# A change to a kernel

A Trainium2 kernel in raw Bass. Each change is traced through the code before it is run; then its result is given, and at the end why.

## The inputs

The reference program's inputs, by name, type and shape:

~~~text
L0_attn_x: float32 [1, 4096, 256]
L0_attn_W_in: float32 [256, 800]
L0_attn_conv_k: float32 [4, 1, 288]
L0_attn_theta: float32 [1, 1, 32, 8, 8]
L0_attn_decay_slopes: float32 [28]
L0_attn_anchor_slopes: float32 [4]
L0_attn_score_scale: float32 [32]
L0_attn_W_re: float32 [8, 8]
L0_attn_W_im: float32 [8, 8]
L0_attn_norm_scale: float32 [16]
L0_attn_W_out: float32 [256, 256]
L0_ffn_w_router: float32 [8, 256]
L0_ffn_w1_stack: float32 [8, 256, 256]
L0_ffn_w2_stack: float32 [8, 256, 256]
L0_ffn_ws1: float32 [512, 256]
L0_ffn_ws2: float32 [256, 512]
~~~

## The kernel

This version passes the check below. Parts that the changes do not touch are left out, as marked.

~~~python
import math
from contextlib import ExitStack
import numpy as np
import concourse.bass as bass
from concourse import mybir
F32 = mybir.dt.float32
F32R = mybir.dt.float32r
I32 = mybir.dt.int32
U32 = mybir.dt.uint32
ALU = mybir.AluOpType
ACT = mybir.ActivationFunctionType
AX = mybir.AxisListType
P = 128
TOKENS, D = 4096, 256
TILES = TOKENS // P
CB = D // P
# ... lines 17 to 21 left out
GROUPS = TILES // GT
GN = GT * P
K, H, M, KQ, TAPS = 32, 8, 8, 4, 4
NDECAY = 28
KH = K * H
CH = K * H * M
HM = H * M
REP = K // KQ
QW = KQ * HM
MEM = KH + K
# ... lines 32 to 39 stand in the diff
MAGIC = 12582912.0
LOG2E = 1.0 / math.log(2.0)
LN2_HI = 0.693359375
LN2_LO = math.log(2.0) - LN2_HI
# ... lines 44 to 53 stand in the diff
    def leave(self, passes):
        assert self.n - self.start == self.per, (self.n - self.start, self.per)
# ... lines 56 to 65 stand in the diff
def build(nc, a):
    with ExitStack() as top:
        def sem(name):
            return top.enter_context(nc.semaphore(name))
        def sb(stack, name, shape, dt=F32):
            return stack.enter_context(nc.sbuf_tensor(name, shape, dt))
        k = {}
        k["x"] = sb(top, "x_all", [P, TILES * D])
        for part in ("hi", "lo"):
            k["w1" + part] = sb(top, "w1" + part, [P, CB * FALL], F32R)
            k["wr" + part] = sb(top, "wr" + part, [P, CB * E], F32R)
            k["wo" + part] = sb(top, "wo" + part, [P, CB * D], F32R)
            k["wc" + part] = sb(top, "wc" + part, [P, CB * TAPS * MEM], F32R)
            k["wq" + part] = sb(top, "wq" + part, [P, CB * 2 * QW], F32R)
        k["theta"] = sb(top, "theta_turns", [P, CH])
# ... lines 81 to 83 left out
        k["ones"] = sb(top, "ones", [P, P])
        k["ones2"] = sb(top, "ones2", [2, P], F32R)
        k["slope"] = sb(top, "neg_slope", [P, K])
        k["sscale"] = sb(top, "score_scale", [P, K])
        k["pos"] = sb(top, "pos_all", [P, TILES])
        k["dist"] = sb(top, "dist_all", [P, TILES])
        k["iota8"] = sb(top, "iota8", [P, E])
        k["st"] = sb(top, "bn_all", [P, TILES * 6])
        k["mean"] = sb(top, "mean_all", [P, TILES])
        k["rstd"] = sb(top, "rstd_all", [P, TILES])
# ... lines 94 to 100 stand in the diff
    def sem(name):
        taken.append(nc.alloc_semaphore(name=name))
        return taken[-1]
    part(sem)
    nc.clear_and_free_semaphores(taken)
    nc.all_engine_barrier()
def rsqrt_rows(ch, v, k, tmp):
    st = k["st"][:, :].rearrange("p (n s) -> p n s", s=6)
    var, t, y = tmp[:, 0:TILES], tmp[:, TILES:2 * TILES], k["rstd"][:, :]
    ch.link(v.tensor_tensor(t, st[:, :, 1], st[:, :, 4], ALU.subtract))
    ch.link(v.tensor_tensor(t, t, t, ALU.mult))
    ch.link(v.tensor_tensor(var, st[:, :, 2], st[:, :, 5], ALU.add))
    ch.link(v.tensor_scalar(var, var, 1.0 / D, EPS, ALU.mult, ALU.add))
    ch.link(v.scalar_tensor_tensor(var, t, 0.25, var, ALU.mult, ALU.add))
# ... lines 115 to 123 left out
def setup(nc, a, k, sem, sb):
    SW = 2560
    with ExitStack() as c:
# ... lines 127 to 131 left out
        zeros, zeroed, slots_zeroed = sb(c, "zeros", [P, 8 * D]), sem("zeroed"), sem("slots_zeroed")
        ipos = sb(c, "ipos", [P, TILES], I32)
        tmp = sb(c, "root_tmp", [P, 2 * TILES])
        weights_in = [sem(f"weights_in{i}") for i in range(3)]
        smalls_in, x_in = sem("smalls_in"), [sem(f"x_in{g}") for g in range(GROUPS)]
        hi_done, lo_done = sem("w_hi_done"), sem("w_lo_done")
        folded, sp_exp, consts, g_chain = sem("folded"), sem("sp_exp"), sem("consts"), sem("setup_pool_chain")
        v_chain, sp_in = sem("setup_dve_chain"), sem("softplus_in")
# ... lines 140 to 147 left out
        with nc.Block() as block:
            @block.sync
            def _(sp):
# ... lines 151 to 153 left out
                sp.wait_ge(zeroed, 1)
                zv = a["slots_x"].rearrange("(n p) d -> p n d", p=P)
                for i in range(SLOT_TILES // 8):
                    sp.dma_start(zv[:, 8 * i:8 * (i + 1), :], zeros[:, :].rearrange("p (n d) -> p n d", d=D)).then_inc(slots_zeroed, 16)
                for i, (n, src, _) in enumerate(loads):
                    if i >= 3:
                        sp.wait_ge(lo_done, i - 2)
                    sp.dma_start(stage[i % 3][:, 0:n].rearrange("p (c f) -> p c f", c=src.shape[1]),
                                 src).then_inc(weights_in[i % 3], 16)
                sp.wait_ge(lo_done, NL)
                winv = a["w_mem"].rearrange("(c p) f -> p c f", p=P)
                sp.dma_start(stage[0][:, 0:CB * MEM].rearrange("p (c f) -> p c f", c=CB), winv).then_inc(smalls_in, 16)
# ... lines 166 to 168 left out
                sp.wait_ge(slots_zeroed, 16 * (SLOT_TILES // 8))
            @block.gpsimd
            def _(g):
# ... lines 172 to 180 left out
                g.memset(k["ones2"][:, :].bitcast(F32), 1.0).then_inc(consts, 1)
                g.iota(ipos[:, :], pattern=[[P, TILES]], base=0, channel_multiplier=1).then_inc(consts, 1)
            @block.scalar
            def _(act):
                bc = lambda ap: ap.partition_broadcast(P)
                act.dma_start(convb[:, :], bc(a["conv_k"])).then_inc(smalls_in, 16)
                act.dma_start(k["theta"][:, :], bc(a["theta"])).then_inc(smalls_in, 16)
# ... lines 188 to 190 left out
                act.dma_start(small[:, 4 * H:4 * H + K], bc(a["slopes"])).then_inc(smalls_in, 16)
                act.dma_start(k["sscale"][:, :], bc(a["score_scale"])).then_inc(smalls_in, 16)
                for i, (n, _, (hi, lo)) in enumerate(loads):
                    act.wait_ge(weights_in[i % 3], 16 * (i // 3 + 1))
                    act.activation(hi, stage[i % 3][:, 0:n], ACT.Copy).then_inc(hi_done, 1)
# ... lines 196 to 198 left out
                for j in range(TAPS):
                    act.wait_ge(folded, j + 1)
                    act.activation(k["wchi"][:, :].rearrange("p (c j f) -> p c j f", c=CB, j=TAPS)[:, :, j, :],
                                   qstage[:, 0:CB * MEM].rearrange("p (c f) -> p c f", c=CB),
                                   ACT.Copy).then_inc(hi_done, 1)
                act.wait_ge(folded, TAPS + 1)
                act.activation(k["wqhi"][:, :], qstage[:, :], ACT.Copy).then_inc(hi_done, 1)
            @block.vector
            def _(v):
# ... lines 208 to 217 left out
                for i, (n, _, (hi, lo)) in enumerate(loads):
                    v.wait_ge(weights_in[i % 3], 16 * (i // 3 + 1))
                    v.wait_ge(hi_done, i + 1)
                    v.tensor_tensor(lo, stage[i % 3][:, 0:n], hi.bitcast(F32), ALU.subtract).then_inc(lo_done, 1)
                v.wait_ge(consts, 2)
                ch.link(v.tensor_copy(k["pos"][:, :], ipos[:, :]))
                ch.link(v.tensor_scalar(k["dist"][:, :], k["pos"][:, :], -1.0, float(TOKENS - 1), ALU.mult, ALU.add))
                v.wait_ge(smalls_in, 16 * 10)
                ch.link(v.tensor_scalar(k["theta"][:, :], k["theta"][:, :], 1.0 / (2.0 * math.pi), None, ALU.mult))
# ... lines 227 to 243 left out
                ch.link(v.tensor_scalar(k["slope"][:, :], q, -1.0, None, ALU.mult))
                wm = stage[0][:, 0:CB * MEM].rearrange("p (c f) -> p c f", c=CB)
                for j in range(TAPS):
# ... lines 247 to 253 left out
                    v.tensor_tensor(k["wclo"][:, :].rearrange("p (c j f) -> p c j f", c=CB, j=TAPS)[:, :, j, :],
                                    qstage[:, 0:CB * MEM].rearrange("p (c f) -> p c f", c=CB),
                                    k["wchi"][:, :].bitcast(F32).rearrange("p (c j f) -> p c j f", c=CB, j=TAPS)[:, :, j, :],
                                    ALU.subtract).then_inc(lo_done, 1)
                v.wait_ge(lo_done, NL + TAPS)
# ... lines 259 to 264 left out
                for cb in range(CB):
# ... lines 266 to 275 left out
                    last = v.tensor_tensor(q2, q2, t, ALU.add)
                    if cb < CB - 1:
                        ch.link(last)
                last.then_inc(folded, 1)
                v.wait_ge(folded, TAPS + 1)
                v.wait_ge(hi_done, NL + TAPS + 1)
                v.tensor_tensor(k["wqlo"][:, :], qstage[:, :], k["wqhi"][:, :].bitcast(F32),
                                ALU.subtract).then_inc(lo_done, 1)
def ffn(nc, a, k, sem, sb, ph, store):
    with ExitStack() as c:
# ... lines 286 to 289 left out
        route(nc, a, k, t, sem, sb, ph + "r_")
        shared(nc, a, k, t, sem, sb, ph + "s_", 0, scatter=True)
        experts(nc, a, k, t, sem, sb, ph + "e_")
        shared(nc, a, k, t, sem, sb, ph + "c_", GROUPS // 2, scatter=False)
        finish(nc, a, k, sem, sb, ph + "z_", store)
# ... lines 295 to 297 left out
def route(nc, a, k, t, sem, sb, ph):
    with ExitStack() as c:
        s = lambda n: sem(ph + n)
# ... lines 301 to 308 left out
        ge, den = (sb(c, ph + n, [P, TILES]) for n in ("ge", "den"))
        W = TILES * E
        oh = [sb(c, f"{ph}oh{j}", [P, W]) for j in range(TOP)]
        both, run, pos, one = (sb(c, ph + n, [P, W]) for n in ("both", "run", "pos", "one"))
# ... lines 313 to 317 left out
        psT = [c.enter_context(nc.psum_tensor(f"{ph}psT{i}", [P, GN], F32)) for i in range(CB)]
# ... lines 319 to 323 left out
        FU = FE // P
        with nc.Block() as block:
            @block.tensor
            def _(pe):
# ... lines 328 to 348 left out
                pe.matmul(psC[:, 0:W], k["ones"][:, :], both[:, :], start=True, stop=True).then_inc(ranks_ready, 1)
            @block.scalar
            def _(act):
                with act.Fori(0, GROUPS) as it:
                    for cb in range(CB):
                        act.wait_ge(xT_ready, it * CB + (cb + 1))
                        act.activation(xh[:, cb * GN:(cb + 1) * GN], psT[cb][:, :], ACT.Copy).then_inc(xh_ready, 1)
                act.wait_ge(gap_ready, 1)
                act.activation(ge[:, :], den[:, :], ACT.Exp).then_inc(exp_ready, 1)
# ... lines 358 to 439 left out
            def _(g):
                g.iota(tile_no[:, :], pattern=[[1, SLOT_TILES]], base=0, channel_multiplier=0).then_inc(iota_ready, 1)
                for u in range(UNITS):
                    cols = slice(u * FU * D, (u + 1) * FU * D)
# ... lines 444 to 456 left out
def shared(nc, a, k, t, sem, sb, ph, g0, scatter):
    HALF = GROUPS // 2
    ST = TILES // HALF
    FSB, F0 = FS // P, E * FE // P
    with ExitStack() as c:
# ... lines 462 to 466 left out
        rows = [sb(c, f"{ph}rows{i}", [P, D if scatter else TOP * D]) for i in range(ST)]
        slot_now = sb(c, ph + "slot_now", [P, ST * TOP], U32)
        idle = sb(c, ph + "idle", [1, ST + 4])
        psT = [c.enter_context(nc.psum_tensor(f"{ph}psT{i}", [P, GN], F32)) for i in range(CB)]
# ... lines 471 to 478 left out
        with nc.Block() as block:
# ... lines 480 to 527 left out
            def _(v):
                X = k["x"]
# ... lines 530 to 537 left out
                def fill(it, i):
                    normalise(v, k, it * ST + i, rows[i][:, :]).then_inc(rows_ready, 1)
# ... lines 540 to 544 left out
                def group(it, last):
                    for cb in range(CB):
                        v.wait_ge(xh_ready, it * CB + (cb + 1))
                        v.tensor_tensor(xl[:, cb * GN:(cb + 1) * GN], psT[cb][:, :],
                                        xh[:, cb * GN:(cb + 1) * GN].bitcast(F32), ALU.subtract).then_inc(xl_ready, 1)
                    for f in range(FSB + 1):
# ... lines 551 to 557 left out
                        if f:
                            v.wait_ge(hh_ready, it * FSB + f)
                            v.tensor_tensor(hl[f - 1][:, :], h[(f - 1) % 2][:, :], hh[f - 1][:, :].bitcast(F32),
                                            ALU.subtract).then_inc(hl_ready, 1)
# ... lines 562 to 564 left out
                    for q in range(2):
                        v.wait_ge(out_ready, 2 * it + (q + 1))
                        xs = X[:, bass.ds((g0 + it) * GT * D + q * 2 * D, 2 * D)]
                        v.scalar_tensor_tensor(xs, psO[q][:, :], 0.5, xs, ALU.mult, ALU.add).then_inc(out_added, 1)
# ... lines 569 to 576 left out
                    else:
                        for i in range(ST):
# ... lines 579 to 581 left out
                            for j in range(TOP):
                                v.scalar_tensor_tensor(xs, rows[i][:, j * D:(j + 1) * D], t["gate"][:, bass.ds(n + j * TILES, 1)],
                                                       xs, ALU.mult, ALU.add).then_inc(rows_ready, 1)
                                v.wait_ge(rows_ready, it * (ST * TOP) + (TOP * i + j + 1))
                            v.bn_stats(k["st"][:, bass.ds(n * 6, 6)], xs).then_inc(stats_done, 1)
# ... lines 587 to 593 left out
            def _(g):
# ... lines 595 to 599 left out
                with g.Fori(0, HALF) as it:
# ... lines 601 to 614 left out
                    g.tensor_tensor(idle[:, ST + 3:ST + 4], idle[:, 0:1], idle[:, 1:2], ALU.add).then_inc(slots_taken, 1)
def experts(nc, a, k, t, sem, sb, ph):
    PAIRS = SLOT_TILES // 2
    PW = 2 * D
    with ExitStack() as c:
        s = lambda n: sem(ph + n)
# ... lines 621 to 637 left out
        def ahead(n, by):
            return not isinstance(n, int) or 0 <= n + by < PAIRS
        def quarter(block, tile):
            return slice(block * D + tile * P, block * D + (tile + 1) * P)
        with nc.Block() as block:
# ... lines 643 to 695 left out
            def _(act):
                def step(n, par):
                    if ahead(n, 2):
                        act.wait_ge(xT_ready, n + 3)
                        need(act, up_ready, n + 1)
                        act.activation(xh[par][:, :], psX[:, :], ACT.Copy).then_inc(xh_ready, 1)
# ... lines 702 to 705 left out
                    if ahead(n, 0):
                        act.wait_ge(hT_ready, n + 1)
                        need(act, down_ready, n - 1)
                        act.activation(hh[par][:, :], psH[:, :], ACT.Copy).then_inc(hh_ready, 1)
                steps(act, step)
            @block.vector
            def _(v):
                def step(n, par):
                    if ahead(n, 2):
                        v.wait_ge(xh_ready, n + 3)
                        need(v, up_ready, n + 1)
                        v.tensor_tensor(xl[par][:, :], psX[:, :], xh[par][:, :].bitcast(F32), ALU.subtract).then_inc(xl_ready, 1)
# ... lines 718 to 722 left out
                    if ahead(n, 0):
                        v.wait_ge(hh_ready, n + 1)
                        need(v, down_ready, n - 1)
                        v.tensor_tensor(hl[par][:, :], psH[:, :], hh[par][:, :].bitcast(F32), ALU.subtract).then_inc(hl_ready, 1)
# ... lines 727 to 733 left out
            def _(sp):
                xv = a["slots_x"].rearrange("(n i p) d -> n p i d", p=P, i=2)
                yv = a["slots_y"].rearrange("(n i p) d -> n p i d", p=P, i=2)
                def load(n, par):
                    sp.dma_start(xs[par][:, :].rearrange("p (i d) -> p i d", i=2),
                                 xv[bass.ds(n, 1)].rearrange("o p i d -> (o p) i d")).then_inc(xs_in[par], 16)
                load(0, 0)
                load(1, 1)
                def step(n, par):
                    if ahead(n, 4):
                        sp.wait_ge(xT_ready, n + 3)
                        load(n + 4, par)
                    if ahead(n, -1):
                        sp.wait_ge(out_ready, n)
# ... lines 748 to 756 left out
                for par in range(2):
                    sp.wait_ge(stored[par], 16 * (PAIRS // 2))
def finish(nc, a, k, sem, sb, ph, store):
    with ExitStack() as c:
        s = lambda n: sem(ph + n)
        tmp = sb(c, ph + "root_tmp", [P, 2 * TILES])
        chain, stored = s("dve_chain"), s("stored")
        with nc.Block() as block:
            if store:
                @block.sync
                def _(sp):
# ... lines 768 to 771 left out
                    sp.wait_ge(stored, 16 * GROUPS)
# ... lines 773 to 777 left out
def attention(nc, a, k, sem, sb):
    X = k["x"]
    TWO_PI = 2.0 * math.pi
    XC = P + TAPS
    with ExitStack() as c:
        s = lambda n: sem("at_" + n)
        xn = sb(c, "at_xn", [P, D])
        xh, xl = ([sb(c, f"at_{n}{i}", [P, CB * XC], F32R) for i in range(2)] for n in ("xh", "xl"))
        turns = sb(c, "at_turns", [P, CH])
        feat = [sb(c, f"at_feat{i}", [P, 2 * CH]) for i in range(2)]
# ... lines 788 to 796 stand in the diff
        pow2 = sb(c, "at_pow2", [P, K], I32)
        y2 = sb(c, "at_y2", [P, 2 * KH])
        y = sb(c, "at_y", [P, KH])
        ys = y
        yh, yl = (sb(c, "at_" + n, [P, KH], F32R) for n in ("yh", "yl"))
        rden = sb(c, "at_rden", [P, 2 * K])
        tmp = sb(c, "at_rt", [P, 2 * TILES])
        ps = lambda n: c.enter_context(nc.psum_tensor("at_ps" + n, [P, 512], F32))
        psT, psK, psQ, psY = ps("T"), ps("K"), ps("Q"), ps("Y")
        psS = [ps(f"S{i}") for i in range(4)]
        den = psY[:, 0:K]
        xT_ready, mem_ready, q_ready, yT_ready = s("xT_ready"), s("mem_ready"), s("q_ready"), s("yT_ready")
        den_ready, sums_ready, out_ready = s("den_ready"), s("sums_ready"), s("out_ready")
        xh_ready, yh_ready, whole_ready, tanh_ready = s("xh_ready"), s("yh_ready"), s("whole_ready"), s("tanh_ready")
        feat_ready, row_ready, q_copied, silu_ready = s("feat_ready"), s("row_ready"), s("q_copied"), s("silu_ready")
# ... lines 812 to 818 stand in the diff
            for n in range(-4, 2):
                step(n, n % 2)
            with eng.Fori(0, pairs) as it:
                if chain:
                    chain.enter(it, per)
# ... lines 824 to 829 left out
        def has(n):
            return not isinstance(n, int) or 0 <= n < TILES
        def first(n):
            return isinstance(n, int) and n == 0
        def ahead(n, by):
            return not isinstance(n, int) or 0 <= n + by < TILES
        with nc.Block() as block:
            @block.tensor
            def _(pe):
                def step(n, par):
                    odd = 1 - par
                    def transposes():
                        if ahead(n, 3):
                            pe.wait_ge(xn_ready, n + 4)
                            need(pe, xl_ready, n + 3)
                            for cb in range(CB):
                                ins = pe.transpose(psT[:, cb * P:(cb + 1) * P], xn[:, cb * P:(cb + 1) * P], k["ident"][:, :])
                            ins.then_inc(xT_ready, 1)
                        if ahead(n, -1):
# ... lines 849 to 854 stand in the diff
                    def project_out():
                        if not ahead(n, -1):
                            return
                        pe.wait_ge(yh_ready, n)
                        pe.wait_ge(yl_ready, n)
                        i = 0
                        for cb in range(CB):
                            for yp, wp in ((yh, "hi"), (yl, "hi"), (yh, "lo")):
# ... lines 863 to 866 left out
                    def project_in():
# ... lines 868 to 874 left out
                        for cb in range(CB):
                            for xp, wp in parts:
                                ins = pe.matmul(psQ[:, :], xp[:, cb * XC + TAPS - 1:cb * XC + TAPS - 1 + P],
                                                k["wq" + wp][:, cb * 2 * QW:(cb + 1) * 2 * QW],
# ... lines 879 to 881 left out
                        need(pe, mem_read, n + 3)
                        total, i = CB * TAPS * 3, 0
                        for cb in range(CB):
                            for j in range(TAPS):
                                for xp, wp in parts:
                                    ins = pe.matmul(psK[:, 0:MEM], xp[:, cb * XC + j:cb * XC + j + P],
                                                    k["wc" + wp][:, (cb * TAPS + j) * MEM:(cb * TAPS + j + 1) * MEM],
                                                    start=(i == 0), stop=(i == total - 1))
# ... lines 890 to 907 stand in the diff
                            if e == OUT_AFTER:
                                project_out()
                                pe.wait_ge(p_ready, n + 1)
                                last = pe.matmul(den, k["tri"][:, :], pw[par][:, :], start=True, stop=first(n))
                                if not first(n):
                                    last = pe.matmul(den, k["ones2"][:, :], carry[:, 2 * CH:ROW], start=False, stop=True)
                                last.then_inc(den_ready, 1)
# ... lines 915 to 920 left out
            def _(act):
                ch = Chain(act, a_chain)
                def step(n, par):
                    odd = 1 - par
                    def rows(lo, hi):
                        if not (has(n) and ahead(n, 1)):
# ... lines 927 to 941 stand in the diff
                        x3 = [t[:, :].rearrange("p (c t) -> p c t", c=CB) for t in xh]
                        if isinstance(n, int) and n == -3:
                            ch.link(act.activation(x3[odd][:, :, 0:TAPS - 1], psT[:, 0:CB * (TAPS - 1)].rearrange(
                                "p (c t) -> p c t", c=CB), ACT.Copy, scale=0.0))
                        else:
                            act.wait_ge(xh_ready, n + 3)
                            ch.link(act.activation(x3[odd][:, :, 0:TAPS - 1],
                                                   x3[par][:, :, P:P + TAPS - 1].bitcast(F32), ACT.Copy))
                        act.activation(x3[odd][:, :, TAPS - 1:TAPS - 1 + P],
                                       psT[:, 0:D].rearrange("p (c t) -> p c t", c=CB), ACT.Copy).then_inc(xh_ready, 1)
                    if ahead(n, -1):
                        act.wait_ge(yT_ready, n)
                        need(act, out_ready, n - 1)
                        act.activation(yh[:, :], psY[:, 0:KH], ACT.Copy).then_inc(yh_ready, 1)
                    rows(2, 4)
                    if ahead(n, 1):
# ... lines 958 to 973 stand in the diff
                ch = Chain(v, v_chain)
                lp, t0, k2, rem, th, t1, t2, _ = (ex[:, i * K:(i + 1) * K] for i in range(8))
# ... lines 976 to 1068 stand in the diff
                steps(v, step, ch, 2 * DVE_LINKS)
                ch.link(v.memset(tmp[:, 0:1], 0.0))
                rsqrt_rows(ch, v, k, tmp)
            @block.gpsimd
# ... lines 1073 to 1078 stand in the diff
                        g.wait_ge(p_ready, n + 2)
                        for i, part in enumerate((1, 0)):
                            g.wait_ge(feat_ready, 2 * n + 3 + i)
# ... lines 1082 to 1110 stand in the diff
    from concourse.bass_utils import run_bass_kernel_spmd
    g = {n[3:]: np.asarray(v) for n, v in inputs.items()}
    nk = KH + K
    w_in = g["attn_W_in"]
    wq = w_in[:, nk:].reshape(D, KQ, H, M, 2)
    arrays = {
# ... lines 1117 to 1122 left out
        "w_qre": wq[..., 0].reshape(D, QW),
# ... lines 1124 to 1141 left out
~~~

## The check

Each version is built for the chip and then run in the instruction-level simulator with its race detector on. The run must end, and the outputs must be finite and agree with the reference within bounds. A version can fail by a data race, a semaphore race, a deadlock, NaN or inf, wrong values, a read of memory that it has not written, or a refusal by the build. The simulator fills memory that was never written with NaN and refuses most reads of bytes that still belong to an earlier tile. The race detector takes semaphore waits and drains, with what follows from them, as order. Queue order serves between TensorE's matmuls and transposes, except in the row-tile case below; on another engine it does not order a compute instruction's write after an earlier compute instruction's read, whatever the distance. It also counts as data races, when nothing orders them, two engines on one PSUM bank and 32-partition quadrant, reads included; two matmuls from different row tiles of one tiling mode into one bank and quadrant; and two Pool instructions in which different Q7 cores both read or both write the same 16 partitions, the cores being counted from each operand's start partition. A wait on an engine's compute instruction covers its earlier compute instructions. Most reads of SBUF or PSUM bytes last written under another tensor's name are refused, padding included.

## Change 1, to the kernel above

~~~diff
--- before.py
+++ after.py
@@ -32,8 +32,8 @@
 CHUNK = REP * HM
 CHUNKS = 2 * KQ
 ROW = 2 * CH + K
-RP = 96
-RW = ROW // RP
+RW = 32
+HALF = (CH // RW, (CH + K) // RW)
 EPS = 1e-5
 TOP = 2
 SLOT_TILES = (TOP * TOKENS + E * (P - 1)) // P // 2 * 2 + 2
@@ -44,10 +44,14 @@
 class Chain:
     def __init__(self, eng, sem):
         self.eng, self.sem, self.base, self.n = eng, sem, 0, 0
-    def link(self, ins):
+    def mark(self, ins):
         ins.then_inc(self.sem, 1)
         self.n += 1
-        self.eng.wait_ge(self.sem, self.base + self.n)
+        return self.base + self.n
+    def wait(self, mark):
+        self.eng.wait_ge(self.sem, mark)
+    def link(self, ins):
+        self.wait(self.mark(ins))
     def enter(self, it, per):
         self.start, self.per, self.before = self.n, per, self.base
         self.base = it * per
@@ -56,10 +60,12 @@
         self.base = 0
         self.n = self.start + self.per * passes
 ACT_LINKS, DVE_LINKS = 2, 17
-OUT_AFTER = 5
+OUT_AFTER = 7
 def chunk_cols(e):
     lo = (1 - e // KQ) * CH + (e % KQ) * CHUNK
     return lo, lo + CHUNK
+def row_cols(e):
+    return e * CHUNK, (e + 1) * CHUNK
 def need(eng, sem, value):
     if not (isinstance(value, int) and value <= 0):
         eng.wait_ge(sem, value)
@@ -94,7 +100,7 @@
         setup(nc, a, k, sem, sb)
         k["moved"] = {ph: [sem(f"{ph}_moved{i}") for i in range(2 * TILES // GROUPS)] for ph in ("f1s", "f1c", "f2s", "f2c")}
         with_semaphores(nc, lambda sem: ffn(nc, a, k, sem, sb, "f1", store=False))
-        attention(nc, a, k, sem, sb)
+        with_semaphores(nc, lambda sem: attention(nc, a, k, sem, sb))
         with_semaphores(nc, lambda sem: ffn(nc, a, k, sem, sb, "f2", store=True))
 def with_semaphores(nc, part):
     taken = []
@@ -788,9 +794,9 @@
         qs = [sb(c, f"at_qs{i}", [P, 2 * QW]) for i in range(2)]
         prod = sb(c, "at_prod", [P, 2 * CHUNK])
         srow = sb(c, "at_srow", [P, ROW])
-        crow = sb(c, "at_crow", [RP, RW])
-        split = sb(c, "at_split", [RP, 2 * RW], F32R)
-        ones, ones_set = sb(c, "at_ones", [RP, RW]), s("ones_set")
+        crow = [sb(c, f"at_crow{i}", [HALF[i], RW]) for i in range(2)]
+        split = [sb(c, f"at_split{i}", [HALF[i], 2 * RW], F32R) for i in range(2)]
+        ones, ones_set = sb(c, "at_ones", [HALF[1], RW]), s("ones_set")
         carry = sb(c, "at_carry", [2, ROW], F32R)
         pw = [sb(c, f"at_p{i}", [P, K]) for i in range(2)]
         ex = sb(c, "at_exp", [P, 8 * K])
@@ -812,7 +818,8 @@
         xn_ready, xl_ready, turns_ready, mem_read = s("xn_ready"), s("xl_ready"), s("turns_ready"), s("mem_read")
         rem_ready, p_ready, frac_ready, prod_done = s("rem_ready"), s("p_ready"), s("frac_ready"), s("prod_done")
         den_read, y_ready, yl_ready, x_added = s("den_read"), s("y_ready"), s("yl_ready"), s("x_added")
-        v_ready, split_ready, row_moved, carry_in = s("v_ready"), s("split_ready"), s("row_moved"), s("carry_in")
+        v_ready = s("v_ready")
+        split_ready, row_moved, carry_in = ([s(f"{n}{i}") for i in range(2)] for n in ("split_ready", "row_moved", "carry_in"))
         v_chain, a_chain = s("dve_chain"), s("act_chain")
         def steps(eng, step, chain=None, per=0):
             pairs = (TILES - 6) // 2
@@ -849,6 +856,8 @@
                             pe.wait_ge(silu_ready, n)
                             need(pe, x_added, n - 1)
                             pe.wait_ge(den_read, n)
+                            if has(n):
+                                pe.wait_ge(row_ready, 9 * n)
                             for cb in range(CB):
                                 ins = pe.transpose(psY[:, cb * P:(cb + 1) * P], ys[:, cb * P:(cb + 1) * P], k["ident"][:, :])
                             ins.then_inc(yT_ready, 1)
@@ -890,18 +899,18 @@
                                     i += 1
                         ins.then_inc(mem_ready, 1)
                     if has(n):
-                        if not first(n):
-                            pe.wait_ge(carry_in, 32 * n)
                         for e in range(CHUNKS):
                             if e % KQ == 0:
+                                if not first(n):
+                                    pe.wait_ge(carry_in[e // KQ], 32 * n)
                                 pe.wait_ge(v_ready, 2 * n + e // KQ + 1)
                             need(pe, prod_done, 8 * n + (e - 3))
                             if ahead(n, 1) or e < 4:
-                                need(pe, row_ready, 8 * n + (e - 3))
+                                need(pe, row_ready, 9 * n + (e - 3) - (0 if e > 3 or first(n) else 1))
                             cols = slice(*chunk_cols(e))
                             last = pe.matmul(psS[e % 4][:, :], k["tri"][:, :], feat[par][:, cols], start=True, stop=first(n))
                             if not first(n):
-                                last = pe.matmul(psS[e % 4][:, :], k["ones2"][:, :], carry[:, cols], start=False, stop=True)
+                                last = pe.matmul(psS[e % 4][:, :], k["ones2"][:, :], carry[:, slice(*row_cols(e))], start=False, stop=True)
                             last.then_inc(sums_ready, 1)
                             if e == 1:
                                 transposes()
@@ -927,15 +936,17 @@
                             return
                         for e in range(lo, hi):
                             act.wait_ge(prod_done, 8 * n + (e + 1))
-                            if e == 0:
-                                need(act, row_moved, 16 * n)
-                            act.activation(srow[96:P, slice(*chunk_cols(e))], psS[e % 4][96:P, :], ACT.Copy).then_inc(row_ready, 1)
+                            if e % KQ == 0:
+                                need(act, row_moved[e // KQ], 16 * n)
+                            act.activation(srow[96:P, slice(*row_cols(e))], psS[e % 4][96:P, :], ACT.Copy).then_inc(row_ready, 1)
                     f = feat[odd]
                     if ahead(n, 1):
                         act.wait_ge(frac_ready, n + 2)
-                        ch.link(act.activation(f[:, 0:CH], f[:, CH:2 * CH], ACT.Abs))
+                        whole_abs = ch.mark(act.activation(f[:, 0:CH], f[:, CH:2 * CH], ACT.Abs))
+                    rows(0, 2)
+                    if ahead(n, 1):
+                        ch.wait(whole_abs)
                         act.activation(f[:, CH:2 * CH], f[:, CH:2 * CH], ACT.Sin, scale=-TWO_PI).then_inc(feat_ready, 1)
-                    rows(0, 2)
                     if ahead(n, 3):
                         act.wait_ge(xT_ready, n + 4)
                         need(act, mem_ready, n + 2)
@@ -958,16 +969,18 @@
                         act.activation(f[:, 0:CH], f[:, 0:CH], ACT.Sin, scale=-TWO_PI,
                                        bias=k["halfpi"][:, 0:1]).then_inc(feat_ready, 1)
                     rows(4, 8)
-                    if ahead(n, 2):
+                    if has(n) and ahead(n, 1):
+                        act.wait_ge(den_read, n + 1)
+                        act.activation(srow[96:P, 2 * CH:ROW], den[96:P, :], ACT.Copy).then_inc(row_ready, 1)
+                    if ahead(n, 2):
+                        act.wait_ge(rem_ready, n + 3)
+                        act.activation(ex[:, 4 * K:5 * K], ex[:, 3 * K:4 * K], ACT.Tanh, scale=0.5).then_inc(tanh_ready, 1)
                         act.wait_ge(q_ready, n + 3)
                         need(act, prod_done, 8 * n + 8)
                         act.activation(qs[par][:, :], psQ[:, :], ACT.Copy).then_inc(q_copied, 1)
                     if has(n):
                         act.wait_ge(y_ready, n + 1)
                         act.activation(ys[:, :], y[:, :], ACT.Silu).then_inc(silu_ready, 1)
-                    if ahead(n, 2):
-                        act.wait_ge(rem_ready, n + 3)
-                        act.activation(ex[:, 4 * K:5 * K], ex[:, 3 * K:4 * K], ACT.Tanh, scale=0.5).then_inc(tanh_ready, 1)
                 steps(act, step, ch, 2 * ACT_LINKS)
             @block.vector
             def _(v):
@@ -976,93 +989,137 @@
                 y2v = y2[:, :].rearrange("p (c f) -> p c f", c=2)
                 def step(n, par):
                     odd = 1 - par
-                    def products(lo, hi):
-                        for e in range(lo, hi) if has(n) else ():
-                            part, q = 1 - e // KQ, e % KQ
-                            v.wait_ge(sums_ready, 8 * n + (e + 1))
-                            if e == 0:
-                                v.wait_ge(q_copied, n + 1)
-                            v.tensor_tensor(prod[:, (e % 2) * CHUNK:(e % 2 + 1) * CHUNK].rearrange("p (r f) -> p r f", r=REP),
-                                            psS[e % 4][:, :].rearrange("p (r f) -> p r f", r=REP),
-                                            qs[par][:, part * QW + q * HM:part * QW + (q + 1) * HM].unsqueeze(1).to_broadcast([P, REP, HM]),
-                                            ALU.mult).then_inc(prod_done, 1)
-                            if e % 2 == 1:
-                                v.wait_ge(prod_done, 8 * n + (e + 1))
-                                ch.link(v.tensor_reduce(y2v[:, part, (q - 1) * HM:(q + 1) * HM],
-                                                        prod[:, :].rearrange("p (c m) -> p c m", m=M), AX.X, ALU.add))
-                    products(0, 4)
+                    def product(e):
+                        if not has(n):
+                            return
+                        part, q = 1 - e // KQ, e % KQ
+                        v.wait_ge(sums_ready, 8 * n + (e + 1))
+                        if e == 0:
+                            v.wait_ge(q_copied, n + 1)
+                        v.tensor_tensor(prod[:, (e % 2) * CHUNK:(e % 2 + 1) * CHUNK].rearrange("p (r f) -> p r f", r=REP),
+                                        psS[e % 4][:, :].rearrange("p (r f) -> p r f", r=REP),
+                                        qs[par][:, part * QW + q * HM:part * QW + (q + 1) * HM].unsqueeze(1).to_broadcast([P, REP, HM]),
+                                        ALU.mult).then_inc(prod_done, 1)
+                    def total(e):
+                        part, q = 1 - e // KQ, e % KQ
+                        v.wait_ge(prod_done, 8 * n + (e + 1))
+                        return ch.mark(v.tensor_reduce(y2v[:, part, (q - 1) * HM:(q + 1) * HM],
+                                                       prod[:, :].rearrange("p (c m) -> p c m", m=M), AX.X, ALU.add))
+                    product(0)
+                    product(1)
+                    if has(n):
+                        summed = total(1)
+                    if ahead(n, 2):
+                        v.wait_ge(mem_ready, n + 3)
+                        need(v, frac_ready, n + 2)
+                        v.tensor_tensor(turns[:, :].rearrange("p (c m) -> p c m", m=M),
+                                        psK[:, 0:KH].unsqueeze(2).to_broadcast([P, KH, M]),
+                                        k["theta"][:, :].rearrange("p (c m) -> p c m", m=M), ALU.mult).then_inc(turns_ready, 1)
+                        v.tensor_tensor(t0, psK[:, KH:MEM], k["sscale"][:, :], ALU.mult).then_inc(mem_read, 1)
+                    if has(n):
+                        ch.wait(summed)
+                    product(2)
+                    if ahead(n, 2):
+                        v.wait_ge(mem_read, n + 3)
+                        m = ch.mark(v.tensor_scalar(t0, t0, 20.0, -20.0, ALU.min, ALU.max))
+                    product(3)
+                    if ahead(n, 2):
+                        ch.wait(m)
+                        v.scalar_tensor_tensor(lp[:, 0:NDECAY], k["slope"][:, 0:NDECAY], k["dist"][:, bass.ds(n + 2, 1)],
+                                               t0[:, 0:NDECAY], ALU.mult, ALU.add)
+                        m = ch.mark(v.scalar_tensor_tensor(lp[:, NDECAY:K], k["slope"][:, NDECAY:K],
+                                                           k["pos"][:, bass.ds(n + 2, 1)], t0[:, NDECAY:K], ALU.mult, ALU.add))
+                    if has(n):
+                        summed = total(3)
+                    if ahead(n, 2):
+                        ch.wait(m)
+                        m = ch.mark(v.tensor_scalar(k2, lp, LOG2E, MAGIC, ALU.mult, ALU.add))
                     if ahead(n, 3):
                         v.wait_ge(xh_ready, n + 4)
                         need(v, mem_ready, n + 2)
                         x3 = [t[:, :].rearrange("p (c t) -> p c t", c=CB) for t in xl]
                         h3 = xh[odd][:, :].rearrange("p (c t) -> p c t", c=CB)
                         if isinstance(n, int) and n == -3:
-                            ch.link(v.memset(x3[odd][:, :, 0:TAPS - 1].bitcast(F32), 0.0))
+                            before = ch.mark(v.memset(x3[odd][:, :, 0:TAPS - 1].bitcast(F32), 0.0))
                         else:
                             v.wait_ge(xl_ready, n + 3)
-                            ch.link(v.tensor_copy(x3[odd][:, :, 0:TAPS - 1],
-                                                  x3[par][:, :, P:P + TAPS - 1].bitcast(F32)))
+                            before = ch.mark(v.tensor_copy(x3[odd][:, :, 0:TAPS - 1],
+                                                           x3[par][:, :, P:P + TAPS - 1].bitcast(F32)))
+                        ch.wait(before)
                         v.tensor_tensor(x3[odd][:, :, TAPS - 1:TAPS - 1 + P],
                                         psT[:, 0:D].rearrange("p (c t) -> p c t", c=CB),
                                         h3[:, :, TAPS - 1:TAPS - 1 + P].bitcast(F32), ALU.subtract).then_inc(xl_ready, 1)
+                    if ahead(n, 2):
+                        ch.wait(m)
+                        m = ch.mark(v.tensor_scalar(k2, k2, -MAGIC, None, ALU.add))
                     if ahead(n, -1):
                         v.wait_ge(yh_ready, n)
                         v.tensor_tensor(yl[:, :], psY[:, 0:KH], yh[:, :].bitcast(F32), ALU.subtract).then_inc(yl_ready, 1)
-                    products(4, 6)
                     if has(n):
+                        ch.wait(summed)
+                    product(4)
+                    if ahead(n, 2):
+                        ch.wait(m)
+                        m = ch.mark(v.scalar_tensor_tensor(rem, k2, -LN2_HI, lp, ALU.mult, ALU.add))
+                    product(5)
+                    if ahead(n, 2):
+                        ch.wait(m)
+                        v.scalar_tensor_tensor(rem, k2, -LN2_LO, rem, ALU.mult, ALU.add).then_inc(rem_ready, 1)
+                    if has(n):
+                        summed = total(5)
+                    if ahead(n, 2):
+                        v.wait_ge(rem_ready, n + 3)
+                        m = ch.mark(v.tensor_scalar(k2, k2, -127.0, 127.0, ALU.max, ALU.add))
+                    if has(n):
+                        ch.wait(summed)
+                    product(6)
+                    if ahead(n, 2):
+                        ch.wait(m)
+                        raised = ch.mark(v.tensor_scalar(pow2[:, :], k2, 8388608.0, None, ALU.mult))
+                    product(7)
+                    if ahead(n, 2):
+                        v.wait_ge(turns_ready, n + 3)
+                        need(v, sums_ready, 8 * (n + 1))
+                        v.tensor_scalar(feat[par][:, 0:CH], turns[:, :], MAGIC, -MAGIC, ALU.add, ALU.add).then_inc(whole_ready, 1)
+                    if has(n):
+                        summed = total(7)
                         v.wait_ge(den_ready, n + 1)
-                        if ahead(n, 1):
-                            need(v, row_moved, 16 * n)
-                            v.tensor_copy(srow[96:P, 2 * CH:ROW], den[96:P, :])
                         v.tensor_scalar(rden[:, 0:K], den, 1e-4, None, ALU.max).then_inc(den_read, 1)
                     if ahead(n, -1):
                         v.wait_ge(out_ready, n)
                         xs = X[:, bass.ds((n - 1) * D, D)]
                         v.tensor_tensor(xs, psY[:, D:2 * D], xs, ALU.add).then_inc(x_added, 1)
-                    products(6, 8)
-                    if ahead(n, 2):
-                        v.wait_ge(mem_ready, n + 3)
-                        need(v, frac_ready, n + 2)
-                        v.tensor_tensor(turns[:, :].rearrange("p (c m) -> p c m", m=M),
-                                        psK[:, 0:KH].unsqueeze(2).to_broadcast([P, KH, M]),
-                                        k["theta"][:, :].rearrange("p (c m) -> p c m", m=M), ALU.mult).then_inc(turns_ready, 1)
-                        v.tensor_tensor(t0, psK[:, KH:MEM], k["sscale"][:, :], ALU.mult).then_inc(mem_read, 1)
-                        v.wait_ge(turns_ready, n + 3)
-                        need(v, sums_ready, 8 * (n + 1))
-                        v.tensor_scalar(feat[par][:, 0:CH], turns[:, :], MAGIC, -MAGIC, ALU.add, ALU.add).then_inc(whole_ready, 1)
                     if has(n):
                         v.wait_ge(den_read, n + 1)
-                        ch.link(v.reciprocal(rden[:, K:2 * K], rden[:, 0:K]))
-                        ch.link(v.tensor_tensor(y2[:, 0:KH], y2[:, 0:KH], y2[:, KH:2 * KH], ALU.add))
+                        inverse = ch.mark(v.reciprocal(rden[:, K:2 * K], rden[:, 0:K]))
+                        ch.wait(summed)
+                        summed = ch.mark(v.tensor_tensor(y2[:, 0:KH], y2[:, 0:KH], y2[:, KH:2 * KH], ALU.add))
+                    if ahead(n, 2):
+                        v.wait_ge(tanh_ready, n + 3)
+                        m = ch.mark(v.tensor_scalar(t1, th, -1.0, 1.0, ALU.mult, ALU.add))
+                    if has(n):
+                        ch.wait(inverse)
+                        ch.wait(summed)
                         need(v, yT_ready, n)
                         v.tensor_tensor(y[:, :].rearrange("p (k h) -> p k h", h=H),
                                         y2[:, 0:KH].rearrange("p (k h) -> p k h", h=H),
                                         rden[:, K:2 * K].unsqueeze(2).to_broadcast([P, K, H]), ALU.mult).then_inc(y_ready, 1)
                     if ahead(n, 2):
-                        v.wait_ge(mem_read, n + 3)
-                        ch.link(v.tensor_scalar(t0, t0, 20.0, -20.0, ALU.min, ALU.max))
-                        v.scalar_tensor_tensor(lp[:, 0:NDECAY], k["slope"][:, 0:NDECAY], k["dist"][:, bass.ds(n + 2, 1)],
-                                               t0[:, 0:NDECAY], ALU.mult, ALU.add)
-                        ch.link(v.scalar_tensor_tensor(lp[:, NDECAY:K], k["slope"][:, NDECAY:K],
-                                                       k["pos"][:, bass.ds(n + 2, 1)], t0[:, NDECAY:K], ALU.mult, ALU.add))
-                        ch.link(v.tensor_scalar(k2, lp, LOG2E, MAGIC, ALU.mult, ALU.add))
-                        ch.link(v.tensor_scalar(k2, k2, -MAGIC, None, ALU.add))
-                        ch.link(v.scalar_tensor_tensor(rem, k2, -LN2_HI, lp, ALU.mult, ALU.add))
-                        v.scalar_tensor_tensor(rem, k2, -LN2_LO, rem, ALU.mult, ALU.add).then_inc(rem_ready, 1)
-                        ch.link(v.tensor_scalar(k2, k2, -127.0, 127.0, ALU.max, ALU.add))
-                        ch.link(v.tensor_scalar(pow2[:, :], k2, 8388608.0, None, ALU.mult))
+                        ch.wait(m)
+                        m = ch.mark(v.reciprocal(t2, t1))
                     if ahead(n, 4):
                         need(v, xT_ready, n + 4)
                         v.tensor_scalar(xn[:, :], X[:, bass.ds((n + 4) * D, D)], k["mean"][:, bass.ds(n + 4, 1)],
                                         k["rstd"][:, bass.ds(n + 4, 1)], ALU.subtract, ALU.mult).then_inc(xn_ready, 1)
+                    if ahead(n, 2):
+                        ch.wait(m)
+                        m = ch.mark(v.scalar_tensor_tensor(t1, th, 1.0, t2, ALU.add, ALU.mult))
                     if ahead(n, -1):
                         v.wait_ge(x_added, n)
                         v.bn_stats(k["st"][:, bass.ds((n - 1) * 6, 6)], X[:, bass.ds((n - 1) * D, D)])
                     if ahead(n, 2):
-                        v.wait_ge(tanh_ready, n + 3)
-                        ch.link(v.tensor_scalar(t1, th, -1.0, 1.0, ALU.mult, ALU.add))
-                        ch.link(v.reciprocal(t2, t1))
-                        ch.link(v.scalar_tensor_tensor(t1, th, 1.0, t2, ALU.add, ALU.mult))
+                        ch.wait(m)
+                        ch.wait(raised)
                         need(v, den_ready, n + 1)
                         need(v, v_ready, 2 * (n + 1))
                         v.tensor_tensor(pw[par][:, :], t1, pow2[:, :].bitcast(F32), ALU.mult).then_inc(p_ready, 1)
@@ -1073,6 +1130,15 @@
             def _(g):
                 g.memset(ones[:, :], 1.0).then_inc(ones_set, 1)
                 g.wait_ge(ones_set, 1)
+                def split_row(n, i):
+                    if has(n) and ahead(n, 1):
+                        rows = HALF[i]
+                        g.wait_ge(row_moved[i], 16 * n + 16)
+                        need(g, carry_in[i], 32 * n)
+                        g.tensor_tensor(split[i][:, 0:RW], crow[i][:, :], ones[0:rows, :], ALU.mult).then_inc(split_ready[i], 1)
+                        g.wait_ge(split_ready[i], 2 * n + 1)
+                        g.tensor_tensor(split[i][:, RW:2 * RW], crow[i][:, :], split[i][:, 0:RW].bitcast(F32),
+                                        ALU.subtract).then_inc(split_ready[i], 1)
                 def step(n, par):
                     odd = 1 - par
                     if ahead(n, 1):
@@ -1082,29 +1148,25 @@
                             f = feat[odd][:, part * CH:(part + 1) * CH].rearrange("p (k f) -> p k f", k=K)
                             g.tensor_tensor(f, f, pw[odd][:, :].unsqueeze(2).to_broadcast([P, K, HM]),
                                             ALU.mult).then_inc(v_ready, 1)
-                    if has(n) and ahead(n, 1):
-                        g.wait_ge(row_moved, 16 * n + 16)
-                        need(g, carry_in, 32 * n)
-                        g.tensor_tensor(split[:, 0:RW], crow[:, :], ones[:, :], ALU.mult).then_inc(split_ready, 1)
-                        g.wait_ge(split_ready, 2 * n + 1)
-                        g.tensor_tensor(split[:, RW:2 * RW], crow[:, :], split[:, 0:RW].bitcast(F32),
-                                        ALU.subtract).then_inc(split_ready, 1)
+                    split_row(n, 0)
                     if ahead(n, 2):
                         g.wait_ge(whole_ready, n + 3)
                         g.tensor_tensor(feat[par][:, CH:2 * CH], feat[par][:, 0:CH], turns[:, :],
                                         ALU.subtract).then_inc(frac_ready, 1)
+                    split_row(n, 1)
                 steps(g, step)
             @block.sync
             def _(sp):
                 def step(n, par):
                     if has(n) and ahead(n, 1):
-                        sp.wait_ge(row_ready, 8 * n + 8)
-                        sp.dma_start(crow[:, :], srow[P - 1:P, :].rearrange("o (r w) -> o r w", r=RP)).then_inc(row_moved, 16)
-                        sp.wait_ge(split_ready, 2 * n + 2)
-                        sp.wait_ge(sums_ready, 8 * n + 8)
-                        for i in range(2):
-                            sp.dma_start(carry[i:i + 1, :].bitcast(F32).rearrange("o (r w) -> o r w", r=RP),
-                                         split[:, i * RW:(i + 1) * RW].bitcast(F32)).then_inc(carry_in, 16)
+                        for i, copied in enumerate((KQ, CHUNKS + 1)):
+                            lo, hi = i * CH, i * CH + HALF[i] * RW
+                            sp.wait_ge(row_ready, 9 * n + copied)
+                            sp.dma_start(crow[i][:, :], srow[P - 1:P, lo:hi].rearrange("o (r w) -> o r w", r=HALF[i])).then_inc(row_moved[i], 16)
+                            sp.wait_ge(split_ready[i], 2 * n + 2)
+                            for part in range(2):
+                                sp.dma_start(carry[part:part + 1, lo:hi].bitcast(F32).rearrange("o (r w) -> o r w", r=HALF[i]),
+                                             split[i][:, part * RW:(part + 1) * RW].bitcast(F32)).then_inc(carry_in[i], 16)
                 steps(sp, step)
 def kernel(**inputs):
     import concourse.bacc as bacc
~~~

### Trace

1. Hunks, in order.
   - Constants: `RP`/`RW` become `RW = 32` and `HALF`.
   - `Chain` gains `mark` and `wait`. `OUT_AFTER` goes from 5 to 7. `row_cols` is added.
   - `attention` is wrapped in `with_semaphores`.
   - `crow`, `split`, `split_ready`, `row_moved` and `carry_in` become pairs; `ones` is resized.
   - PE `transposes` gains a wait on `row_ready`. The sums loop gains two `carry_in` waits, a new `row_ready` count and new carry columns.
   - ACT: row copies use `row_cols`, Sin moves after `rows(0, 2)`, the copy of `den` moves here from DVE, and Tanh moves up.
   - DVE: the whole step is interleaved with marks.
   - Pool: `split_row` per half. SP: two moves per tile, and the wait on `sums_ready` is gone.

2. Shapes. CH = 32·8·8 = 2048, CHUNK = 8·64 = 512, ROW = 4128. HALF = (64, 65). Half 0 covers columns 0 to 2048; half 1 covers 2048 to 2048 + 65·32 = 4128, exactly ROW. `crow[1]` is [65, 32], `ones` is [65, 32], and `ones[0:rows, :]` fits both. All Pool operands start at the tensor's first partition. Shapes agree.

3. Column order. `row_cols(e)` for e = 0..3 gives 0 to 2048 and for e = 4..7 gives 2048 to 4096. ACT writes `srow` with it and PE reads `carry` with it, so the two orders match, although `feat` still uses `chunk_cols`. The denominator keeps 4096 to 4128.

4. Does dropping `sp.wait_ge(sums_ready, 8 * n + 8)` let the carry DMA overwrite what PE reads? Half 0 waits `row_ready` at 9n+4. Copy e = 3 waits `prod_done` 8n+4, whose product waited `sums_ready` 8n+4, which sits on the carry matmul. Half 1 waits 9n+9, which is the `den` copy, after `den_read` n+1, after `den_ready` n+1, whose last matmul reads `carry[:, 2 * CH:ROW]`. Both halves are ordered.

5. `row_ready` counts: 8 rows plus `den`, so 9 per tile, for n = 0..30. At PE, tile n, e = 0 reuses psS[0] from e = 4 of tile n-1: needed 9(n-1)+5 = 9n-4; the formula gives 9n-3-1 = 9n-4. For e = 3: needed 9n-1, given 9n-1. For e = 4: needed 9n+1, given 9n+1. At n = 0, e < 4 is dropped by `need`. At n = 31, e < 4 counts tile 30, and 9·31 = 279 is reached. Counts hold.

6. DMA semaphores. `carry_in[i]` gains 32 per tile; waits are at 32n, and the next tile's pair starts only after `split_ready[i]` 2n+2. Pool writes `split[i]` after `carry_in[i]` 32n, so the previous DMA has read it. `crow[i]` is rewritten only after SP has passed `split_ready[i]` 2n. Each `srow` half waits `row_moved[e // KQ]` at e = 0 and e = 4; the `den` columns belong to half 1, covered by the wait at e = 4. No ambiguous wait appears.

7. Chain count on DVE in a full step: totals 4; clamp, lp, k2, k2, `before`, rem, k2 and `raised` 8; `inverse` and `summed` 2; t1, t2, t1 3. Sum 17, equal to `DVE_LINKS`. ACT still has two marks.

8. Does DVE deadlock by waiting `mem_ready` n+3 before product 2? PE's `project_in` waits `need(pe, mem_read, n + 3)` at step n, so it makes `mem_ready` n+4 there; n+3 belongs to the step before. Its call position is left out, but the value is available from step n-1. Tanh precedes the wait on `y_ready` in ACT, and DVE waits `tanh_ready` only after `rem_ready`. No cycle shows.

9. Moved read: ACT now reads `den[96:P, :]`, where `den = psY[:, 0:K]`. `psY` is [P, 512] F32, exactly one 2 KiB bank. PE writes to psY: `transposes` at tile n+1 waits `row_ready` 9(n+1), so it follows the copy. That wait closes the PE side.

10. What about DVE in the same bank? The first DVE read is `v.tensor_scalar(rden[:, 0:K], den, 1e-4, ...).then_inc(den_read, 1)`; ACT waits `den_read` n+1, so that pair is ordered. The next DVE instruction is
   `v.wait_ge(out_ready, n)` then `v.tensor_tensor(xs, psY[:, D:2 * D], xs, ALU.add).then_inc(x_added, 1)`.
   It reads psY columns 256 to 511 on all 128 partitions, so quadrant 96..127 of the same bank.

11. Does `out_ready` n delay that read past the ACT copy? At tile n, e = 7, PE runs `project_out()` before the `den` matmul, so `out_ready` n is already met when `den_ready` n+1 rises. DVE passes this wait at once after `rden`. It does not wait for `row_ready` anywhere.

12. Does ACT wait for `x_added`? Its lines are `act.wait_ge(den_read, n + 1)` and `act.activation(srow[96:P, 2 * CH:ROW], den[96:P, :], ACT.Copy)`. Preceding waits in the step (`prod_done`, `yT_ready`, `whole_ready`-side work) all concern instructions earlier than this `x_added`. Only `x_added` for tile n-2 is known, through PE's `need(pe, x_added, n - 1)`. So nothing orders the two reads either way.

13. First trip: n = 0 has no `x_added` instruction (`ahead(0, -1)` is false). At n = 1, DVE's add for tile 0 and ACT's copy of `den` for tile 1 both become ready after `den_read` 2. The same at n = 2..30. Before the change, both reads were on DVE. The Trainium skill's PSUM page says that ScalarE and VectorE reading one bank and quadrant at once is a collision, even at disjoint columns; the check counts reads too.

14. Remaining psY users: ACT's `yh` read and DVE's `yl` read are ordered by `yh_ready`; PE's `project_out` writes psY after `yh_ready` and `yl_ready` n. The `den` matmul follows in queue order. These hold.

15. Weighing. Counts, halves, columns and the dropped `sums_ready` wait hold up. The one fault is the unordered pair in psY's bank, quadrant 3, met from tile 1 on, with no semaphore path between them on any schedule. The forecast is that the race detector reports a PSUM bank conflict between ACT's `den` copy and DVE's residual add.

Verdict before the run: it fails with a data race (chance of passing: 5 in 100).

### Result

The version failed with a data race.

~~~text
PsumBankConflict: PSUM bank conflict (core 0): Activation READ(at_psY) and the earlier DVE READ(at_psY) both use PSUM bank 3, partitions 96-127, and nothing orders them: the earlier instruction is DVE instruction #877 and engine Activation is only synchronized with DVE instructions through #876.
Prior Instruction I-4789 : DVE TensorTensor wait:S[at_out_ready]>=1 out=[dt.float32@x_all_set:[[8192, 128], [1, 256]]] in=[dt.float32@at_psY_set+256:[[512, 128], [1, 256]], dt.float32@x_all_set:[[8192, 128], [1, 256]]] op=AluOpType.add  update:S[at_x_added]++1
Current Instruction I-4282 : ACT Activation wait:S[at_den_read]>=2 out=[dt.float32@at_srow_set+400384:[[4128, 32], [1, 32]]] in=[dt.float32@at_psY_set+49152:[[512, 32], [1, 32]], 0, 1, 0] func=ActivationFunctionType.Copy  update:S[at_row_ready]++1
~~~

## Trying a fix

Steps 10 to 13 found this: ACT I-4282 copies `den` after `at_den_read` 2, which reaches DVE only to #876, while I-4789 (#877) reads the same bank 3, partitions 96-127. The copy must also wait `x_added` n; PE's next `transposes` already waits for that copy.

~~~diff
--- before.py
+++ after.py
@@ -972,4 +972,5 @@
                     if has(n) and ahead(n, 1):
                         act.wait_ge(den_read, n + 1)
+                        need(act, x_added, n)
                         act.activation(srow[96:P, 2 * CH:ROW], den[96:P, :], ACT.Copy).then_inc(row_ready, 1)
                     if ahead(n, 2):
~~~

The residual add of step n raises `x_added` to n, so the copy follows it; at n = 0 there is no add and `need` drops the wait. A cycle is the new risk, but the add waits only for `out_ready` n, which PE gives before the `den` matmul, so none shows. DVE's next psY read follows a later `yh_ready`. A second fault hidden by the early stop is the main doubt. Chance of passing: 85 in 100.

The patched version passed the check.

The run confirms that the wait closes the pair, and no second fault shows; the patched version was not run on a chip. The patch cures the fault: ACT's copy now comes after the residual add of the same step. It gives up the overlap of these two reads, which share a bank and quadrant, and keeps every part of the change.

## Why change 1 failed

The rule that decides the case stands in the Trainium skill's PSUM page and in the check: accesses by two engines to one bank and quadrant can collide when nothing orders them, reads included, even where the columns are disjoint. A wait on `den_read` covers `rden` and what DVE issued before it, not the add that follows.

In the kernel before the change DVE itself copied `den`, so both of these reads were on one engine.

A chip would be at risk too: by the PSUM page, overlapping reads mostly return wrong data and raise `PSUM_COLLISION`. Whether these two overlap in time there was not run.

The trace in hindsight. The forecast before the first run was right. Steps 10 to 12 decide it and hold, and the message bears out the n = 1 trip of step 13. Recounted: 65·32 + 2048 = 4128, 9 `row_ready` increments per tile, 17 DVE marks, and step 12's "Only `x_added` for tile n-2 is known" all hold. Step 8 leans on the left-out call position of `project_in`. The failing run stopped at this conflict; the patched version, with the same counts and halves, passed the check, which supports steps 2 to 8 in the simulator only.

To carry over. When a read of a PSUM tile moves from one engine to another, list every read and write of that bank and quadrant by the other engines, disjoint columns included, and check that each is ordered before or after the moved read. A wait on one instruction does not cover those that its engine issues later.
